# A change to a kernel

A Trainium2 kernel in raw Bass. Each change is traced through the code before it is run; then its result is given, and at the end why.

## The inputs

From the reference program:

~~~python
kernel_name = 'mk_gps_d1_gnn_r32_877eb1'
~~~

The reference program's inputs, by name, type and shape:

~~~text
x: float32 [625, 768]
src: int32 [10625]
dst: int32 [10625]
L0_gnn_W1s: float32 [768, 768]
L0_gnn_b1s: float32 [768]
L0_gnn_W1d: float32 [768, 768]
L0_gnn_b1d: float32 [768]
L0_gnn_attn1: float32 [8, 96]
L0_gnn_ln1_w: float32 [768]
L0_gnn_ln1_b: float32 [768]
L0_gnn_Wos: float32 [768, 768]
L0_gnn_bos: float32 [768]
L0_gnn_Wod: float32 [768, 768]
L0_gnn_bod: float32 [768]
L0_gnn_attno: float32 [1, 768]
L0_gnn_lno_w: float32 [768]
L0_gnn_lno_b: float32 [768]
L0_mix_qkv_w: float32 [2304, 768]
L0_mix_qkv_b: float32 [2304]
L0_mix_proj_w: float32 [768, 768]
L0_mix_proj_b: float32 [768]
L0_mix_proj_mat: float32 [256, 64]
L0_ffn_gate_weight: float32 [8, 768]
L0_ffn_gate_bias: float32 [8]
L0_ffn_w1: float32 [8, 512, 768]
L0_ffn_w2: float32 [8, 768, 512]
L0_ffn_w3: float32 [8, 512, 768]
L0_ffn_sw1: float32 [512, 768]
L0_ffn_sw2: float32 [768, 512]
L0_ffn_sw3: float32 [512, 768]
~~~

## The kernel

This version passes the check below. Parts that the changes do not touch are left out, as marked.

~~~python
from contextlib import ExitStack
import concourse.bass as bass
from concourse import mybir
ACT = mybir.ActivationFunctionType
ALU = mybir.AluOpType
AX = mybir.AxisListType
F32 = mybir.dt.float32
F32R = mybir.dt.float32r
F16 = mybir.dt.float16
I32 = mybir.dt.int32
N = 625
P = 125
T = N // P
D = 768
KC = D // 128
HALF = D // 2
# ... lines 17 to 27 left out
PARTS = ((0, 112), (112, 125))
ROW_PARTS = (((0, 128),),) * 4 + (PARTS,)
HEADS1 = 8
DH1 = D // HEADS1
Z_HEADS = 5
DX = D + HEADS1
# ... lines 34 to 37 left out
ROUTED = EXPERTS - 1
CAP = 128
# ... lines 40 to 42 left out
TREE = N // 2
BL = CAP // 128
JOBS_MIN = -(-2 * N // CAP) // 2 * 2
JOBS = -(-((2 * N + ROUTED * (CAP - 1)) // CAP) // 2) * 2
NB = (JOBS + 2) * BL
# ... lines 48 to 53 left out
def build(nc, x, src, dst, W1s, b1s, W1d, b1d, attn1, ln1_w, ln1_b, Wos, bos, Wod, bod, attno, lno_w,
          lno_b, qkv_wT, qk_bcols, v_brow, proj_wT, proj_b, proj_matT, gate_wT, gate_bias, moe_w, out):
    ctx = ExitStack()
    with ctx:
        def sem(name):
            return ctx.enter_context(nc.semaphore(name))
        def sb(name, shape, dt, stack=ctx):
            return stack.enter_context(nc.sbuf_tensor(name, shape, dt))
        def zone(tensors):
            with ExitStack() as here:
                return [sb(name, shape, dt, here) for name, shape, dt in tensors]
        def dram(name, shape, dt=F32):
            return nc.dram_tensor(name, shape, dt, kind="Internal").ap()
        WL = [DX, D + 1]
        table_src = [dram(f"table_src{l}", (N, WL[l])) for l in range(2)]
        table_dst = [dram(f"table_dst{l}", (N + 1, WL[l])) for l in range(2)]
        HL = [HEADS1, 1]
        dense_logits = [dram(f"dense_logits{l}", (CELLS, HL[l])) for l in range(2)]
        xf_rows = dram("xf_rows", (N, D))
        y_rows = dram("y_rows", (2 * N + 128, D))
        ident = sb("ident", [128, 128], F32)
        iota_i = sb("iota_i", [128, TP], I32)
        iota_h = sb("iota_h", [128, TP], F16)
        edge_i = sb("edge_i", [ET, 2, EP], I32)
# ... lines 78 to 81 left out
        src_i = sb("src_i", [EP, ET], I32)
        dst_i = sb("dst_i", [EP, ET], I32)
        cell_i = sb("cell_i", [EP, ET], I32)
# ... lines 85 to 92 left out
        den = sb("den", [P, T, HEADS1], F32)
        rden = sb("rden", [P, T, HEADS1], F32)
        mix_rden = sb("mix_rden", [P, T, MH], F32)
        qk_bias = sb("qk_bias", [128, 2 * KC], F32)
        cw = sb("cw", [P, T, EXPERTS], F32)
        gate_s = sb("gate_s", [P, T, 8], F32)
        gate_k = sb("gate_k", [P, T, 8], F32)
        gate_r = sb("gate_r", [P, T, 8], F32)
        gate_t = sb("gate_t", [P, T, 8], F32)
        gate_g = sb("gate_g", [P, T, 4], F32)
        gate_b = sb("gate_b", [P, 8], F32)
        gate_w_raw = sb("gate_w_raw", [128, KC, 8], F32)
        gate_w_hi = sb("gate_w_hi", [128, KC, 8], F32R)
        gate_w_lo = sb("gate_w_lo", [128, KC, 8], F32R)
        ones_row = sb("ones_row", [1, P], F32)
        token_i = sb("token_i", [P, T, 2, 2], I32)
        token_f = sb("token_f", [P, T, 2, 2], F32)
        empty_i = sb("empty_i", [128, 1], I32)
        empty_f = sb("empty_f", [128, 1], F32)
        choice = sb("choice", [P, 3, T, 2], F32)
        block_hot = sb("block_hot", [P, 2 * T, NB], F32)
        empty_row = sb("empty_row", [128, NB], F32)
        place = sb("place", [P, T, 8], F32)
        step_f = sb("step_f", [P, T, 8], F32)
        routed = sb("routed", [P, T, 8], F32)
        numbers = sb("numbers", [P, 128], F32)
        job_count = sb("job_count", [P, 8], F32)
        job_end = sb("job_end", [P, 9], F32)
# ... lines 121 to 127 stand in the diff
        lower = sb("lower", [P, P], F32)
        ones = sb("ones", [P, P], F32)
        lst = sb("lst", [128, NB, 4], I32)
        gather_i = sb("gather_i", [128, BL], I32)
        scatter_i = sb("scatter_i", [128, BL], I32)
        counts, rows = zone([("counts", [P, T, N], F32), ("rows", [128, 4, D], F32)])
        (hid,) = zone([("hid", [128, 2, IC, TP], F32R)])
        hid_t, hid_rows, raw4, raw5, y_sb = zone([("hid_t", [128, 2, IC, CAP], F32R), ("hid_rows", [128, INTER], F32),
                                                   ("raw4", [128, PIECE], F32), ("raw5", [128, PIECE], F32), ("y_sb", [128, D], F32)])
        sb("zone_d", [128, T * N + 4 * D], F32)
        raw3, xg = zone([("raw3", [128, PIECE], F32), ("xg", [128, D], F32)])
        _, slot_hot, entries = zone([("under_hot", [128, PIECE], F32), ("slot_hot", [P, 2 * T, 128], F32), ("entries", [P, 2 * T, NB, 3], F32)])
        fs = sb("fs", [P, T, DX], F32)
        (wraw8,) = zone([("wraw8", [128, KC, HALF], F32)])
        xt = sb("xt", [128, T * D], F32)
        xt_v = xt[:, 0:KC * N].rearrange("p (k n) -> p k n", k=KC)
        x2 = xt[0:P, :].rearrange("p (t d) -> p t d", t=T)
        (at,) = zone([("at", [128, 2, KC, TP], F32R)])
        mix_qt, mix_kt, mix_v, mix_kp, mix_kv = zone([
            ("mix_qt", [128, 2, N], F32), ("mix_kt", [128, 2, N], F32), ("mix_v", [P, 2, T, 2, MD + 1], F32),
            ("mix_kp", [P, 2, T, MF], F32), ("mix_kv", [128, 2, 2, MD + 1], F32)])
        de, dl_b, dl_a, dl_c, _, dpt1, tree, elu_o_t, elu_m_t = zone([
            ("de", [P, DE_SLOTS, N], F32), ("dl_b", [128, N * 8], F32), ("dl_a", [128, N * 8], F32), ("dl_c", [128, N * 8], F32),
            ("under_raw", [P, 2 * KC * TP + 4 * KC * HALF + 2 * KC * HALF - DE_SLOTS * N - 3 * N * 8], F32), ("dpt", [P, 4 * N], F32),
            ("tree", [P, TREE * 8], F32), ("elu_o", [P, D], F32), ("elu_m", [P, D], F32)])
        dl1_all = (dl_a, dl_b, dl_c)
        dl1 = tuple(v[0:P, :] for v in dl1_all)
        (atg,) = zone([("atg", [128, 2, KC, CAP], F32R)])
        sb("zone_a", [128, 2 * KC * TP], F32)
        wp0, wp1, wraw0, wraw1, fd_stage = zone([
            ("wp0", [128, 2, KC, HALF], F32R), ("wp1", [128, 2, KC, HALF], F32R),
            ("wraw0", [128, KC, HALF], F32), ("wraw1", [128, KC, HALF], F32), ("fd_stage", [P, T, DX], F32)])
        ring_s, ring_d, hot_s, hot_d = zone([
            ("ring_s", [EP, G, DX], F32), ("ring_d", [EP, G, DX], F32),
            ("hot_s", [EP, G, TP], F16), ("hot_d", [EP, G, TP], F16)])
        _, mix_w, pmt, v_row, mix_out, mix_qp = zone([
            ("under_ring", [P, 2 * G * DX], F32), ("mix_w", [128, 2, KC, 3 * 128], F32),
            ("pmt", [128, MF], F32), ("v_row", [1, D], F32), ("mix_out", [P, T, MH, MD + 1], F32),
            ("mix_qp", [128, 2, 2, N], F32)])
        _, wraw9, wp8, wp9 = zone([
            ("under_ring2", [P, 2 * G * DX], F32), ("wraw9", [128, KC, HALF], F32),
            ("wp8", [128, 2, KC, HALF], F32R), ("wp9", [128, 2, KC, HALF], F32R)])
        wp, wraw = [wp0, wp1] * 4 + [wp8, wp9], [wraw0, wraw1] * 4 + [wraw8, wraw9]
        _, neg = zone([
            ("under_neg", [P, 6 * KC * HALF + T * DX], F32), ("neg", [128, NEG_W], F32)])
        dl2_all, dpt2, elu_o2, elu_m2 = zone([
            ("dl2", [128, T, N], F32), ("dpt2", [P, 4 * N], F32), ("elu_o2", [P, D], F32), ("elu_m2", [P, D], F32)])
        _, gnn, _, xf = zone([
            ("under_gnn", [P, 2 * G * DX], F32), ("gnn", [P, T, D], F32),
            ("under_xf", [P, 6 * 6 * INTER - 2 * G * DX - 2 * T * D], F32), ("xf", [P, T, D], F32)])
# ... lines 178 to 189 stand in the diff
        edge_f_ready, edge_tr_full, idx_ready = sem("edge_f_ready"), sem("edge_tr_full"), sem("idx_ready")
        mix_ones = sem("mix_ones")
        small_loaded = sem("small_loaded")
        rows_loaded = {name: sem("rows_" + name) for name in ("gat1", "ln1", "attn2", "gat2s", "gat2d", "ln2", "proj")}
        ln_var, ln_std, ln_done = sem("ln_var"), sem("ln_std"), sem("ln_done")
        tr_full, tr_hi, tr_lo = sem("tr_full"), sem("tr_hi"), sem("tr_lo")
        raw_loaded = [sem(f"raw_loaded{i}") for i in range(2)]
        w_hi, w_lo = sem("w_hi"), sem("w_lo")
        mm_full, mm_used = sem("mm_full"), sem("mm_used")
        src_written = [sem(f"src_written{l}") for l in range(2)]
        dst_written = [sem(f"dst_written{l}") for l in range(2)]
        pool_turn = sem("pool_turn")
        pool_const = sem("pool_const")
        neg_ready, filled = sem("neg_ready"), [sem(f"filled{l}") for l in range(2)]
        gathered = [sem(f"gathered{j}") for j in range(G)]
        ext_ready, att_scaled = sem("ext_ready"), sem("att_scaled")
        z_ready, mul_ready = [sem(f"z_ready{l}") for l in range(2)], [sem(f"mul_ready{l}") for l in range(2)]
        z_moved = sem("z_moved")
        edge_done = [sem(f"edge_done{l}") for l in range(2)]
        scattered = [sem(f"scattered{w}") for w in range(W)]
        hot_square, hot_d_ready = sem("hot_square"), sem("hot_d_ready")
        hot_ready, hot_used, counts_ready = sem("hot_ready"), sem("hot_used"), sem("counts_ready")
        dl_loaded = [[sem(f"dl_loaded{l}_{i}") for i in range((3, T)[l])] for l in range(2)]
        max_ready = [sem(f"max_ready{l}") for l in range(2)]
        exp_ready = [sem(f"exp_ready{l}") for l in range(2)]
        probs_ready = [sem(f"probs_ready{l}") for l in range(2)]
        pt_full = [sem(f"pt_full{l}") for l in range(2)]
        pt_copied = [sem(f"pt_copied{l}") for l in range(2)]
        agg_full = [sem(f"agg_full{l}") for l in range(2)]
        elu_min = [sem(f"elu_min{l}") for l in range(2)]
        elu_max = [sem(f"elu_max{l}") for l in range(2)]
        elu_exp = [sem(f"elu_exp{l}") for l in range(2)]
        out_ready = [sem(f"out_ready{l}") for l in range(2)]
        mixc_loaded = sem("mixc_loaded")
        mixw_loaded = [sem(f"mixw_loaded{i}") for i in range(2)]
        mix_full, mix_used = sem("mix_full"), sem("mix_used")
        mixr_done = sem("mixr_done")
        mixo_done = sem("mixo_done")
        xagain_loaded = sem("xagain_loaded")
        gate_full, gate_exp, gate_done = sem("gate_full"), sem("gate_exp"), sem("gate_done")
        gw_hi, gw_lo = sem("gw_hi"), sem("gw_lo")
        eraw_loaded = [sem(f"eraw_loaded{i}") for i in range(6)]
        dispatch_const, xf_stored = sem("dispatch_const"), sem("xf_stored")
        routed_ready, place_full, place_read = sem("routed_ready"), sem("place_full"), sem("place_read")
        jobs_ready, entries_ready, list_full, list_ready = (sem(n) for n in ("jobs_ready", "entries_ready", "list_full", "list_ready"))
        landed = sem("landed")
        gather_i_ready, scatter_i_ready = sem("gather_i_ready"), sem("scatter_i_ready")
        xg_loaded, ht_full = sem("xg_loaded"), sem("ht_full")
        tg_full, tg_hi, tg_lo, w1_used = sem("tg_full"), sem("tg_hi"), sem("tg_lo"), sem("w1_used")
        y_loaded = [sem(f"y_loaded{t}") for t in range(T)]
        sum_done = sem("sum_done")
        up_hi, up_lo, w2_hi, w2_lo = (sem(n) for n in ("up_hi", "up_lo", "w2_hi", "w2_lo"))
        up_full, silu_done, hid_f, hid_hi, hid_lo = (sem(n) for n in
            ("up_full", "silu_done", "hid_f", "hid_hi", "hid_lo"))
        down_full, down_used = sem("down_full"), sem("down_used")
        out_stored = sem("out_stored")
        step = sem("step")
        astep = sem("astep")
        def pt_psum(u):
            return ps[0:P, 2 * (u % 2):2 * (u % 2) + 2, :].rearrange("p a b -> p (a b)")[:, 512 - 4 * P:512 + P]
        z_ps = ps[:, 7, 0:Z_HEADS * DH1]
        att_ps = ps[:, 6:8, :].rearrange("p a b -> p (a b)")[:, 1024 - D:1024]
        def tr_psum(n, t):
            if n == 0:
                b = 2 * ((t + 2) % 4)
            elif n == 1:
                b = 6
            else:
                b = 2 * (t % 2) if n == 3 else 4
            return (ps[:, b:b + 2, :].rearrange("p a b -> p (a b)")[:, 512 - 4 * P:512 + 2 * P]
                    .rearrange("p (k n) -> p k n", k=KC))
        def first(g):
            return isinstance(g, int) and g == 0
        def jobs(eng, start, body, finish):
            start()
            for g in range(2):
                body(g)
            with eng.Fori(1, JOBS_MIN // 2) as m:
                for parity in range(2):
                    body(2 * m + parity)
            eng.wait_ge(jobs_ready, 1)
            count = eng.value_load(jobs_i[0:1, 0:1], min_val=JOBS_MIN, max_val=JOBS)
            with eng.Fori(JOBS_MIN // 2, JOBS // 2) as m:
# ... lines 273 to 275 left out
            finish(eng.value_load(jobs_i[0:1, 1:2], min_val=JOBS_MIN - 1, max_val=JOBS - 1))
        def tg_psum():
            return (ps[:, 2:4, :].rearrange("p a b -> p (a b)")[:, 1024 - D:1024]
# ... lines 279 to 286 left out
        cell_rows = [[dense_logits[l][t * P * N:(t * P + 128) * N, :].rearrange("(p s) h -> p (s h)", p=128) for t in range(T)]
# ... lines 288 to 299 left out
        def row(v):
            return v.rearrange("(a d) -> a d", a=1).to_broadcast([128, D])
        @block.sync
        def _(sp):
            for t in range(T):
                for a, b in ROW_PARTS[t]:
                    sp.dma_start(b1_all[a:b, t, :], x[t * P + a:t * P + b, :]).then_inc(x_loaded[t], 16)
# ... lines 307 to 320 left out
            sp.dma_start(gate_b[:, :], gate_bias.rearrange("(a d) -> a d", a=1).to_broadcast([P, 8])).then_inc(small_loaded, 16)
# ... lines 322 to 329 left out
            def store_table(l, n):
                table, rows_of, written = ((table_src[l], fs, src_written[l]), (table_dst[l], fd_stage, dst_written[l]))[n]
                for t in range(T):
# ... lines 333 to 336 left out
                    if n == 1 and t == 0:
                        sp.dma_start(table[N:N + 1, :], rows_of[0:1, 0, 0:WL[l]]).then_inc(written, 16)
            def load_logits(l):
# ... lines 340 to 344 left out
                for c in range(T):
                    if l == 1:
                        sp.dma_start(dl2_all[:, c, :], cell_rows[l][c]).then_inc(dl_loaded[l][c], 16)
# ... lines 348 to 407 left out
                    store_xf()
                if q >= 4:
                    sp.wait_ge(up_lo, q - 3)
                load_piece(ROUTED, q, q % 4)
            def load_pieces(g, qs):
                at_job = slice(g, g + 1) if isinstance(g, int) else bass.ds(g, 1)
                e = sp.value_load(job_expert[0:1, at_job], min_val=0, max_val=ROUTED)
                for q in qs:
                    if q >= 4:
                        if not first(g):
                            sp.wait_ge(w2_lo, 2 * g + q - 3)
                    elif not first(g):
                        sp.wait_ge(up_lo, 4 * g + q + 1)
                    elif q < 2:
                        sp.wait_ge(w2_lo, q + 1)
                    else:
                        sp.wait_ge(up_lo, q + 1)
                    load_piece(e, q, q)
            def load_job(g):
                load_pieces(g + 1, range(4))
                load_pieces(g, (4, 5))
            sp.wait_ge(jobs_ready, 1)
            load_pieces(0, range(4))
            sp.wait_ge(down_full, 10)
            load_job(0)
            with sp.Fori(1, JOBS_MIN) as g:
                load_job(g)
            count = sp.value_load(jobs_i[0:1, 0:1], min_val=JOBS_MIN, max_val=JOBS)
# ... lines 436 to 448 stand in the diff
        @block.gpsimd
        def _(pool):
            pool.memset(ident[:, :], 0.0).then_inc(const_ready, 1)
            pool.wait_ge(const_ready, 1)
            pool.affine_select(out=ident[:, :], in_=ident[:, :], compare_op=ALU.not_equal, fill=1.0, base=0,
                               pattern=[[-1, 128]], channel_multiplier=1).then_inc(const_ready, 1)
            pool.iota(iota_i[:, :], pattern=[[1, TP]], base=0, channel_multiplier=0).then_inc(const_ready, 1)
            pool.memset(eps_ln[:, :], LN_EPS).then_inc(const_ready, 1)
            pool.iota(edge_i[:, 0, :], pattern=[[1, EP]], base=0, channel_multiplier=0)
            pool.iota(edge_i[:, 1, :], pattern=[[0, EP]], base=N, channel_multiplier=0).then_inc(pads_ready, 1)
            pool.memset(neg[:, :], NEG).then_inc(neg_ready, 1)
            pool.memset(ones[:, :], 1.0)
            pool.memset(lower[:, :], 1.0).then_inc(pool_const, 1)
            pool.wait_ge(pool_const, 1)
            pool.iota(empty_i[:, :], pattern=[[0, 1]], base=2 * N + 1, channel_multiplier=1)
            pool.iota(token_i[:, :, :, 0], pattern=[[P, T], [0, 2]], base=0, channel_multiplier=1)
            pool.iota(token_i[:, :, :, 1], pattern=[[2 * P, T], [1, 2]], base=1, channel_multiplier=2).then_inc(dispatch_const, 1)
            pool.affine_select(out=lower[:, :], in_=lower[:, :], compare_op=ALU.is_gt, fill=0.0, base=0,
                               pattern=[[1, P]], channel_multiplier=-1).then_inc(dispatch_const, 1)
            def edges(l):
                def edge_rows(t):
                    return slice(0, EP if t < ET - 1 else LAST_ROWS)
                def gather_src(t):
                    j, p = t % G, edge_rows(t)
                    pool.indirect_dma_start(
                        out=ring_s[p, j, 0:WL[l]], out_offset=None, in_=table_src[l],
                        in_offset=bass.IndirectOffsetOnAxis(ap=src_i[p, t:t + 1], axis=0)).then_inc(gathered[j], 16)
                def gather_dst(t):
# ... lines 477 to 513 left out
            def scatter_rows(g):
                if not first(g):
                    pool.wait_ge(landed, 16 * g)
# ... lines 517 to 520 left out
                pool.indirect_dma_start(
                    out=y_rows, out_offset=bass.IndirectOffsetOnAxis(ap=scatter_i[:, 0:1], axis=0),
                    in_=y_sb[:, :], in_offset=None).then_inc(landed, 16)
# ... lines 524 to 539 left out
        def _(act):
            ticks = [0]
            def after(ins):
                ticks[0] += 1
                ins.then_inc(astep, 1)
                act.wait_ge(astep, ticks[0])
# ... lines 546 to 569 left out
            act.dma_start(cell_fill[0], neg[:, :].unsqueeze(1).to_broadcast([128, fills[0], NEG_W])).then_inc(filled[0], 16)
            weights_hi([1])
            weights_hi([2, 3])
            act.dma_start(cell_fill[1], neg[:, :].unsqueeze(1).to_broadcast([128, fills[1], NEG_W])).then_inc(filled[1], 16)
# ... lines 574 to 595 left out
            for c in range(T):
                act.copy(counts[:, c, 0:512], ps[0:P, c, :])
                b, o = (5, c * 113) if c < 4 else (6, 0)
                last = act.copy(counts[:, c, 512:N], ps[0:P, b, o:o + 113])
            last.then_inc(counts_ready, 1)
            def dense(l):
                H = HL[l]
                pt = dpt1 if l == 0 else dpt2
                def exps(u):
# ... lines 605 to 611 left out
                    else:
                        o = i = dl2[:, c, :]
                    act.activation(o, i, ACT.Exp, bias=mxv[:, c, h:h + 1]).then_inc(exp_ready[l], 1)
                def copy_probs(v):
# ... lines 616 to 619 left out
                    act.copy(pt[:, m * N:(m + 1) * N], pt_psum(v)).then_inc(pt_copied[l], 1)
# ... lines 621 to 755 left out
        def _(dve):
            ticks = [0]
            def after(ins):
                ticks[0] += 1
                ins.then_inc(step, 1)
                dve.wait_ge(step, ticks[0])
# ... lines 762 to 769 left out
            def normalise(t, src, dst):
                return dve.tensor_scalar(dst, src, mv[:, t, 0:1], rstd[:, t:t + 1], ALU.subtract, ALU.mult)
            def normalise_rows(t, v):
                after(dve.scalar_tensor_tensor(out=v, in0=v, scalar=mv[:, t, 0:1], in1=rows[0:P, 0, :],
                                               op0=ALU.subtract, op1=ALU.mult))
                return dve.scalar_tensor_tensor(out=v, in0=v, scalar=rstd[:, t:t + 1], in1=rows[0:P, 1, :],
                                                op0=ALU.mult, op1=ALU.add)
# ... lines 777 to 785 left out
            def products_out(q, dest, bias_row, name, attention=False, tiles=range(T)):
                h = q % 2
                dve.wait_ge(rows_loaded[name], 48 if name == "gat1" else 16)
                for t in tiles:
                    u = 5 * q + t
                    dve.wait_ge(mm_full, u + 1)
                    dve.tensor_tensor(dest[:, t, h * HALF:(h + 1) * HALF], ps[0:P, u % 4, 0:HALF],
                                      rows[0:P, bias_row, h * HALF:(h + 1) * HALF], ALU.add).then_inc(mm_used, 1)
                    if attention:
                        dve.wait_ge(mm_used, u + 1)
                        heads = HL[q // 4]
                        DH = D // heads
                        for a in range(heads * h // 2, heads * (h + 1) // 2):
                            part = slice(a * DH, (a + 1) * DH)
                            last = dve.tensor_tensor_reduce(elu_o_t[:, part], dest[:, t, part], rows[0:P, 2, part], 0.2, 0.0,
                                                            ALU.mult, ALU.add, dest[:, t, D + a:D + a + 1])
                        if h == 1:
                            last.then_inc(ext_ready, 1)
            for t in range(T + 3):
                if t < T:
                    dve.wait_ge(x_loaded[t], 16 * len(ROW_PARTS[t]))
# ... lines 807 to 831 left out
            dve.tensor_scalar(dst_bias[:, :], dst_f[:, :], -0.25, None, ALU.mult)
            dve.scalar_tensor_tensor(out=cell_i[:, :], in0=dst_f[:, :], scalar=float(N), in1=src_f[:, :],
                                     op0=ALU.mult, op1=ALU.add).then_inc(idx_ready, 1)
            dve.wait_ge(dispatch_const, 2)
            dve.tensor_copy(numbers[:, :], iota_i[0:P, 0:128])
# ... lines 837 to 843 left out
            def scale_attention(l):
                dve.wait_ge(ext_ready, (2 * l + 2) * T)
                dve.tensor_scalar((rows[:, 2, :], att_ps)[l], rows[:, 2, :], 0.8, None, ALU.mult).then_inc(att_scaled, 1)
            def landed_rows(l, t):
                dve.wait_ge(gathered[t % G], gathers(l, t))
            def edge_sum(l, t):
                j = t % G
                dve.tensor_tensor(ring_s[:, j, 0:WL[l]], ring_s[:, j, 0:WL[l]], ring_d[:, j, 0:WL[l]], ALU.add).then_inc(z_ready[l], 1)
            def edges_first():
                def hot(t):
                    if t >= G:
                        dve.wait_ge(hot_used, t - G + 1)
                    dve.tensor_scalar(hot_s[:, t % G, :], iota_h[:, :], src_f[:, t:t + 1], None, ALU.is_equal).then_inc(hot_ready, 1)
# ... lines 857 to 859 left out
                def summed(t):
                    landed_rows(0, t)
                    v = ring_s[:, t % G, Z:DX]
                    dve.tensor_tensor(v, v, ring_d[:, t % G, Z:DX], ALU.add)
                    dve.wait_ge(z_moved, t + 1)
                    dve.tensor_tensor(z_ps, z_ps, ring_s[:, t % G, 0:Z], ALU.add).then_inc(z_ready[0], 1)
                def weigh(t):
                    dve.wait_ge(z_ready[0], t + 1)
                    o = by_head(ring_d[:, t % G, :])
                    dve.scalar_tensor_tensor(out=o[:, 0:Z_HEADS, 0:DH1], in0=z_ps.rearrange("p (h d) -> p h d", d=DH1), scalar=0.0,
                                             in1=rows[:, 2, 0:Z].rearrange("p (h d) -> p h d", d=DH1), op0=ALU.max, op1=ALU.mult)
                    dve.scalar_tensor_tensor(out=o[:, Z_HEADS:HEADS1, 0:DH1],
                                             in0=ring_s[:, t % G, Z:D].rearrange("p (h d) -> p h d", d=DH1), scalar=0.0,
                                             in1=rows[:, 2, Z:D].rearrange("p (h d) -> p h d", d=DH1), op0=ALU.max, op1=ALU.mult)
                    dve.tensor_copy(o[:, :, DH1:DH1 + 1], ring_s[:, t % G, D:DX].unsqueeze(2)).then_inc(mul_ready[0], 1)
                def heads(t):
                    dve.wait_ge(mul_ready[0], t + 1)
                    dve.tensor_reduce(logits[:, t, :], by_head(ring_d[:, t % G, :]), AX.X, ALU.add).then_inc(edge_done[0], 1)
# ... lines 878 to 888 left out
            def edges_second():
                def weigh(t):
                    dve.wait_ge(z_ready[1], t + 1)
                    j = t % G
                    dve.scalar_tensor_tensor(out=ring_d[:, j, 0:D], in0=ring_s[:, j, 0:D], scalar=0.0, in1=att_ps,
                                             op0=ALU.max, op1=ALU.mult, accum_out=head_sum[:, t % 2, 0:1]).then_inc(mul_ready[1], 1)
                def total(t):
                    dve.wait_ge(mul_ready[1], t + 1)
                    dve.tensor_tensor(logits[:, t, 0:1], head_sum[:, t % 2, 0:1], ring_s[:, t % G, D:D + 1], ALU.add).then_inc(edge_done[1], 1)
# ... lines 898 to 912 left out
            def divide(t):
                dve.tensor_tensor(b1[:, t, :].rearrange("p (h d) -> p h d", d=MD), mix_out[:, t, :, 0:MD],
                                  mix_rden[:, t, :].unsqueeze(2).to_broadcast([P, MH, MD]), ALU.mult).then_inc(mixo_done, 1)
            def project(i):
# ... lines 917 to 927 left out
                elif i < PROJ_STEPS:
# ... lines 929 to 932 left out
                    dve.tensor_tensor(x2[:, t, q * HALF:(q + 1) * HALF], ps[0:P, u % 4, 0:HALF],
                                      b1[:, t, q * HALF:(q + 1) * HALF], ALU.add).then_inc(mm_used, 1)
            edges_first()
            def dense(l):
                H = HL[l]
                DH = D // H
                elu_o, elu_m = elu_o_t[:, :], elu_m_t[:, :]
                def maxima(c):
                    dve.wait_ge(dl_loaded[l][c], 16)
                    after(dve.tensor_reduce(mxv[:, c, 0:1], dl2[:, c:c + 1, :], AX.X, ALU.max))
# ... lines 943 to 951 left out
                def joined(c):
                    w = TREE * 8 // 8
                    after(dve.tensor_copy(tree[:, w:w + 8], dl1[c % 3][:, 2 * TREE * 8:N * 8]))
                    after(dve.tensor_reduce(mxv[:, c, :], tree[:, 0:w + 8].rearrange("p (s h) -> p h s", h=H), AX.X, ALU.max))
                    negate(c)
                def negate(c):
                    dve.tensor_scalar(mxv[:, c, 0:H], mxv[:, c, 0:H], -1.0, None, ALU.mult).then_inc(max_ready[l], 1)
                def probs(u):
                    c, h = divmod(u, H)
                    dve.wait_ge(exp_ready[l], u + 1)
                    e = de[:, u % DE_SLOTS, :] if l == 0 else dl2[:, c, :]
                    dve.tensor_tensor_reduce(e, e, counts[:, c, :], 1.0, 0.0, ALU.mult, ALU.add,
# ... lines 964 to 976 left out
                for u in range(H * T + OUT_LAG + 2):
# ... lines 978 to 989 left out
                    if rest == 0 and 1 <= c <= T:
# ... lines 991 to 996 left out
                        for b in range(2):
                            last = dve.tensor_tensor(
                                elu_o[:, b * HALF:(b + 1) * HALF].rearrange("p (h d) -> p h d", d=DH),
                                pv[:, b, :].rearrange("p (h d) -> p h d", d=DH),
                                rden[:, c, 4 * b:4 * b + 4].unsqueeze(2).to_broadcast([P, 4, DH]), ALU.mult)
                        after(last)
                        dve.tensor_scalar(elu_m, elu_o, 0.0, None, ALU.min).then_inc(elu_min[l], 1)
                        dve.scalar_tensor_tensor(out=elu_o, in0=elu_o, scalar=0.0, in1=b1[:, c, :],
                                                 op0=ALU.max, op1=ALU.add).then_inc(elu_max[l], 1)
# ... lines 1006 to 1008 left out
                    if rest == 0 and 1 <= c <= T:
# ... lines 1010 to 1012 left out
                        dve.scalar_tensor_tensor(out=b1[:, c, :], in0=elu_m, scalar=-1.0, in1=elu_o,
                                                 op0=ALU.add, op1=ALU.add).then_inc(out_ready[l], 1)
# ... lines 1015 to 1025 left out
            def second():
                dve.wait_ge(mm_used, 50)
                dve.memset(at[:, :, :, N:TP].bitcast(F32), 0.0)
# ... lines 1029 to 1031 left out
                for c in range(T + 1):
                    if c < T:
                        dve.wait_ge(agg_full[1], c + 1)
                        pv = ps[0:P, 4 + 2 * (c % 2):6 + 2 * (c % 2), 0:HALF]
                        dve.tensor_scalar(elu_m2[:, :].rearrange("p (a d) -> p a d", a=2), pv, rden[:, c, 0:1], 0.0,
                                          ALU.mult, ALU.min).then_inc(elu_min[1], 1)
                    if c >= 1:
                        o = gnn[:, c - 1, :]
                        ln_rstd(2, c - 1)
                        after(dve.scalar_tensor_tensor(out=o, in0=o, scalar=mv[:, c - 1, 0:1], in1=rows[0:P, 0, :],
                                                       op0=ALU.subtract, op1=ALU.mult))
                        after(dve.scalar_tensor_tensor(out=x2[:, c - 1, :], in0=o, scalar=rstd[:, c - 1:c], in1=x2[:, c - 1, :],
                                                       op0=ALU.mult, op1=ALU.add))
                        ln_stats(c - 1, x2[:, c - 1, :])
                    if c >= 3:
                        transposed_lo(3, c - 3)
                    if c < T:
                        dve.wait_ge(elu_exp[1], c + 1)
                        dve.wait_ge(elu_max[1], c + 1)
                        dve.scalar_tensor_tensor(out=gnn[:, c, :], in0=elu_m2[:, :], scalar=-1.0, in1=elu_o2[:, :],
                                                 op0=ALU.add, op1=ALU.add).then_inc(out_ready[1], 1)
                        dve.wait_ge(out_ready[1], c + 1)
                        ln_stats(c, gnn[:, c, :])
                    if c >= 1:
                        ln_rstd(3, c - 1)
                        normalise(c - 1, x2[:, c - 1, :], xf[:, c - 1, :]).then_inc(ln_done, 1)
# ... lines 1058 to 1089 left out
            split_lo(None, (2, 3))
            def cmp(o, a, b, op):
                after(dve.tensor_tensor(o, a, b, op))
            dve.wait_ge(gate_exp, 1)
            after(dve.tensor_scalar(gate_s[:, :, :], gate_s[:, :, :], 1.0, None, ALU.add))
            after(dve.reciprocal(gate_s[:, :, :], gate_s[:, :, :]))
            after(dve.tensor_tensor(gate_k[:, :, :], gate_s[:, :, :], gate_b[:, :].unsqueeze(1).to_broadcast([P, T, 8]), ALU.add))
            pairs = gate_k[:, :, :].rearrange("p t (g e) -> p t g e", e=2)
            after(dve.tensor_tensor(gate_g[:, :, :], pairs[:, :, :, 0], pairs[:, :, :, 1], ALU.add))
            def ranks(score, n):
                after(dve.memset(gate_r[:, :, 0:n], 0.0))
                for i in range(n):
                    o = score[:, :, i:i + 1]
                    if i > 0:
                        dve.tensor_tensor(gate_t[:, :, 0:i], o.to_broadcast([P, T, i]), score[:, :, 0:i], ALU.is_gt)
                    if i + 1 < n:
                        dve.tensor_tensor(gate_t[:, :, i + 1:n], o.to_broadcast([P, T, n - i - 1]), score[:, :, i + 1:n], ALU.is_ge)
                    after(dve.memset(gate_t[:, :, i:i + 1], 0.0))
                    after(dve.tensor_tensor(gate_r[:, :, 0:n], gate_r[:, :, 0:n], gate_t[:, :, 0:n], ALU.add))
            ranks(gate_g, 4)
            after(dve.tensor_scalar(gate_t[:, :, 0:4], gate_r[:, :, 0:4], 2.0, -BIG, ALU.is_ge, ALU.mult))
            gt2 = gate_t[:, :, 0:4].unsqueeze(3).to_broadcast([P, T, 4, 2])
            after(dve.tensor_tensor(pairs, pairs, gt2, ALU.add))
            ranks(gate_k, 8)
            after(dve.tensor_scalar(gate_t[:, :, :], gate_r[:, :, :], 2.0, None, ALU.is_lt))
            after(dve.tensor_tensor(gate_s[:, :, :], gate_s[:, :, :], gate_t[:, :, :], ALU.mult))
            after(dve.tensor_reduce(gate_g[:, :, 0:1].rearrange("p t a -> p (t a)"), gate_s[:, :, :], AX.X, ALU.add))
            after(dve.tensor_scalar(gate_g[:, :, 0:1], gate_g[:, :, 0:1], 1e-6, None, ALU.add))
# ... lines 1118 to 1125 stand in the diff
                entry(j, cw[:, :, 0:8], choice[:, 2, :, j])
            after(dve.memset(before[:, 0, :], 0.0))
            def places():
                dve.wait_ge(place_full, 1)
                dve.tensor_copy(place[:, :, :], ps[0:P, 3, 320:360].rearrange("p (t e) -> p t e", t=T))
                dve.tensor_copy(step_f[:, :, :], ps[0:P, 3, 360:400].rearrange("p (t e) -> p t e", t=T)).then_inc(place_read, 1)
                dve.wait_ge(place_read, 1)
                for t in range(T):
                    after(dve.tensor_tensor(before[:, t + 1, :], before[:, t, :], step_f[:, t, :], ALU.add))
                after(dve.tensor_scalar(job_count[:, :], before[:, T, :], 0.0, None, ALU.is_gt))
                for m in range(CAP, N, CAP):
                    after(dve.scalar_tensor_tensor(out=job_count[:, :], in0=before[:, T, :], scalar=float(m),
                                                   in1=job_count[:, :], op0=ALU.is_gt, op1=ALU.add))
                after(dve.memset(job_end[:, 0:1], 0.0))
                for e in range(ROUTED):
                    after(dve.tensor_tensor(job_end[:, e + 1:e + 2], job_end[:, e:e + 1], job_count[:, e:e + 1], ALU.add))
                after(dve.tensor_tensor(job_cmp[:, :, :], numbers[:, 0:JOBS + 1].unsqueeze(2).to_broadcast([P, JOBS + 1, 8]),
                                        job_end[:, 1:9].unsqueeze(1).to_broadcast([P, JOBS + 1, 8]), ALU.is_ge))
# ... lines 1144 to 1149 stand in the diff
                after(dve.tensor_scalar(blocks_f[:, :, :], place[:, :, :], 128.0, None, ALU.is_ge))
                for m in range(256, N, 128):
                    after(dve.scalar_tensor_tensor(out=blocks_f[:, :, :], in0=place[:, :, :], scalar=float(m),
                                                   in1=blocks_f[:, :, :], op0=ALU.is_ge, op1=ALU.add))
                dve.scalar_tensor_tensor(out=place[:, :, :], in0=blocks_f[:, :, :], scalar=-128.0, in1=place[:, :, :],
                                         op0=ALU.mult, op1=ALU.add)
                after(dve.tensor_tensor(list_block[:, :, :], list_block[:, :, :], blocks_f[:, :, :], ALU.add))
                for j in range(2):
                    entry(j, place[:, :, :], choice[:, 0, :, j])
                    entry(j, list_block[:, :, :], choice[:, 1, :, j])
                def of_choice(c, width):
                    return choice[:, c, :, :].rearrange("p t j -> p (t j)").unsqueeze(2).to_broadcast([P, 2 * T, width])
                dve.tensor_tensor(slot_hot[:, :, :], numbers[:, :].unsqueeze(1).to_broadcast([P, 2 * T, 128]), of_choice(0, 128), ALU.is_equal)
                after(dve.tensor_tensor(block_hot[:, :, :], numbers[:, 0:NB].unsqueeze(1).to_broadcast([P, 2 * T, NB]), of_choice(1, NB), ALU.is_equal))
                for c in range(3):
                    v = (of_choice(2, NB) if c == 2 else
                         token_f[:, :, :, c].rearrange("p t j -> p (t j)").unsqueeze(2).to_broadcast([P, 2 * T, NB]))
                    last = dve.tensor_tensor(entries[:, :, :, c], block_hot[:, :, :], v, ALU.mult)
                last.then_inc(entries_ready, 1)
            def read_list():
                dve.wait_ge(list_full, 1)
                v = ps[:, 3, 400:400 + 3 * NB].rearrange("p (b c) -> p b c", c=3)
                dve.tensor_copy(lst[:, :, 0], v[:, :, 0])
                dve.tensor_copy(lst[:, :, 2].bitcast(F32), v[:, :, 2])
                after(dve.tensor_scalar(empty_row[:, :], v[:, :, 1], 0.0, empty_f[:, 0:1], ALU.is_equal, ALU.mult))
                dve.scalar_tensor_tensor(out=lst[:, :, 1], in0=v[:, :, 1], scalar=-1.0, in1=empty_row[:, :],
                                         op0=ALU.add, op1=ALU.add).then_inc(list_ready, 1)
            dve.wait_ge(xf_stored, 16 * len(PARTS) * T)
            split_lo(None, (4, 5))
            for j in range(IC):
                a = 4 * (j % 2) + 2
                dve.wait_ge(silu_done, j + 1)
                dve.tensor_tensor(silu[:, j % 2, 0:314], silu[:, j % 2, 0:314], ps[:, a, 0:314], ALU.mult)
                dve.tensor_tensor(silu[:, j % 2, 314:TP], silu[:, j % 2, 314:TP], ps[:, a + 1, 0:312], ALU.mult).then_inc(hid_f, 1)
# ... lines 1184 to 1190 left out
            for u in range(10):
# ... lines 1192 to 1195 left out
                dve.tensor_tensor(x2[:, t, h * HALF:(h + 1) * HALF], x2[:, t, h * HALF:(h + 1) * HALF],
                                  ps[0:P, down_bank(u), 0:HALF], ALU.add).then_inc(down_used, 1)
            def tokens_lo(g):
                dve.wait_ge(tg_hi, g + 1)
                dve.tensor_tensor(atg[:, 1, :, :], tg_psum(), atg[:, 0, :, :].bitcast(F32), ALU.subtract).then_inc(tg_lo, 1)
            def hidden_lo(g):
                dve.wait_ge(hid_hi, g + IC + 1)
                dve.tensor_tensor(hid_t[:, 1, :, :], ps[:, HT_BANK, :].rearrange("p (j n) -> p j n", j=IC),
                                  hid_t[:, 0, :, :].bitcast(F32), ALU.subtract).then_inc(hid_lo, 1)
            def weighted(g):
                if not first(g):
                    dve.wait_ge(landed, 16 * g)
                w = lst[:, bass.ds(g, 1), 2].bitcast(F32)
                for h in range(2):
                    dve.wait_ge(down_full, 2 * g + h + 11)
                    dve.tensor_scalar(y_sb[:, h * HALF:(h + 1) * HALF], ps[:, DOWN_BANKS[h], 0:HALF], w, None, ALU.mult).then_inc(down_used, 1)
            def start():
                tokens_lo(0)
            def body(g):
                if not first(g):
                    hidden_lo(g - 1)
                split_lo(g + 1, (0, 1))
                dve.wait_ge(silu_done, g + IC + 1)
                if not first(g):
                    dve.wait_ge(ht_full, g)
                dve.tensor_tensor(hid_rows[:, :], silu[:, 0, 0:INTER], ps[:, 1, :], ALU.mult).then_inc(hid_f, 1)
                tokens_lo(g + 1)
                split_lo(g + 1, (2, 3))
                if not first(g):
                    weighted(g - 1)
                split_lo(g, (4, 5))
            def finish(last):
# ... lines 1228 to 1239 stand in the diff
                pe.matmul(o, lt(0), r(0), start=start, stop=False)
                pe.matmul(o, lt(0), r(1), start=False, stop=False)
                return pe.matmul(o, lt(1), r(0), start=False, stop=stop)
            def transposes(n, t, src):
                if n == 2:
                    pe.wait_ge(mixo_done, t + 1)
                else:
                    pe.wait_ge(ln_done, (n - (n == 3)) * T + t + 1)
                back = (4, 1, 1, 2)[n]
                if t >= back:
                    pe.wait_ge(tr_lo, n * T + t - back + 1)
                elif n == 1:
                    pe.wait_ge(elu_min[0], 4)
                elif n == 3:
                    pe.wait_ge(pt_copied[1], T)
                for k in range(KC):
                    last = pe.transpose(tr_psum(n, t)[:, k, :], src[:, t, k * 128:(k + 1) * 128], ident[0:P, 0:P])
                last.then_inc(tr_full, 1)
            def products(q, n, tiles=range(T)):
                pe.wait_ge(w_lo, q + 1)
                for t in tiles:
                    pe.wait_ge(tr_lo, n * T + t + 1)
                    u = 5 * q + t
                    if u >= 4:
                        pe.wait_ge(mm_used, u - 3)
                    if q >= 8:
                        for r in (3, 1):
                            pe.matmul(ps[0:P, u % 4, 0:HALF], ones_row[:, :], rows[0:1, r, (q - 8) * HALF:(q - 7) * HALF],
# ... lines 1268 to 1287 left out
            cbanks = [(c, 0, 0, 512) for c in range(T)] + [(5 if c < 4 else 6, c * 113 if c < 4 else 0, 512, N) for c in range(T)]
# ... lines 1289 to 1298 left out
            def dense(l):
                H = HL[l]
                DH = D // H
                pt = dpt1 if l == 0 else dpt2
                for u in range(H * T + AGG_LAG):
                    if u < H * T:
# ... lines 1305 to 1308 left out
                        e = de[:, u % DE_SLOTS, :] if l == 0 else dl2[:, c, :]
# ... lines 1310 to 1315 left out
                    if v >= 0:
# ... lines 1317 to 1321 left out
                        for part in range(1 if H > 1 else 2):
# ... lines 1323 to 1325 left out
                            for s in range(T):
                                last = pe.matmul(o, pt[:, m * N + s * P:m * N + (s + 1) * P], fs[:, s, col:col + w],
# ... lines 1328 to 1414 left out
            w2v = [we[:, 4 + s, :].rearrange("p (k d) -> p k d", d=D) for s in range(2)]
            pe.wait_ge(up_lo, 4)
            for j in range(IC):
# ... lines 1418 to 1430 left out
                if j == 1:
                    pe.wait_ge(hid_f, 1)
                    pe.wait_ge(dispatch_const, 2)
                    pe.wait_ge(routed_ready, 1)
                    rt = routed[:, :, :].rearrange("p t e -> p (t e)")
# ... lines 1436 to 1513 left out
MIX_COLS = ((0, 313), (313, N))
# ... lines 1515 to 1525 left out
def lay_out(inputs):
# ... lines 1527 to 1533 left out
    g['qk_bcols'] = a['L0_mix_qkv_b'][:2 * D].reshape(2 * KC, 128).T
    g['v_brow'] = a['L0_mix_qkv_b'][2 * D:].reshape(1, D)
# ... lines 1536 to 1548 left out
def kernel(**inputs):
# ... lines 1550 to 1560 left out
    args['out'] = nc.dram_tensor("out_0_dram", (N, D), _mybir.dt.from_np(_np.dtype('float32')), kind="ExternalOutput").ap()
# ... lines 1562 to 1564 left out
~~~

## The check

Each version is built for the chip and then run in the instruction-level simulator with its race detector on. The run must end, and the outputs must be finite and agree with the reference within bounds. A version can fail by a data race, a semaphore race, a deadlock, NaN or inf, wrong values, a read of memory that it has not written, or a refusal by the build. The simulator fills memory that was never written with NaN and refuses most reads of bytes that still belong to an earlier tile.

## Change 1, to the kernel above

~~~diff
--- before.py
+++ after.py
@@ -121,7 +121,7 @@
         job_cmp = sb("job_cmp", [P, JOBS + 1, 8], F32)
         job_expert_f = sb("job_expert_f", [P, JOBS + 1], F32)
         job_expert = sb("job_expert", [P, JOBS + 1], I32)
-        jobs_i = sb("jobs_i", [P, 2], I32)
+        jobs_i = sb("jobs_i", [P, 3], I32)
         blocks_f = sb("blocks_f", [P, T, 8], F32)
         list_block = sb("list_block", [P, T, 8], F32)
         before = sb("before", [P, T + 1, 8], F32)
@@ -178,12 +178,13 @@
         (we,) = zone([("we", [128, 6, 6 * INTER], F32R)])
         _, eraw, silu = zone([("under_we", [128, 6 * 6 * INTER], F32), ("eraw", [128, 3, PIECE], F32),
                               ("silu", [128, 2, TP], F32)])
-        (y_in_all,) = zone([("y_in", [128, T, 2, D], F32)])
-        dl2, y_in = dl2_all[0:P], y_in_all[0:P]
+        (y_late_all,) = zone([("y_late", [128, T, D], F32)])
+        dl2 = dl2_all[0:P]
         raws = [eraw[:, 0, :], eraw[:, 1, :], eraw[:, 2, :], raw3[:, :], raw4[:, :], raw5[:, :]]
         sb("zone_c", [128, 6 * 6 * INTER + 3 * PIECE + 2 * TP - T * D], F32)
         b1_all = sb("b1", [128, T, D], F32)
         b1 = b1_all[0:P]
+        y_all = (b1_all, y_late_all)
         ps = ctx.enter_context(nc.psum_tensor("ps", [128, 8, 512], F32))
         x_loaded = [sem(f"x_loaded{t}") for t in range(T)]
         idx_loaded, const_ready, pads_ready = sem("idx_loaded"), sem("const_ready"), sem("pads_ready")
@@ -436,13 +437,18 @@
             with sp.Fori(JOBS_MIN, JOBS) as g:
                 with sp.If(count > g):
                     load_job(g)
+            def load_y(j):
+                for t in range(T):
+                    for a, b in ROW_PARTS[t]:
+                        sp.dma_start(y_all[j][a:b, t, :], y_rows[2 * (P * t + a):2 * (P * t + b), :]
+                                     .rearrange("(p j) d -> p j d", j=2)[:, j, :]).then_inc(y_loaded[t], 16)
+            lower_done = sp.value_load(jobs_i[0:1, 2:3], min_val=-(-N // CAP), max_val=JOBS)
+            sp.wait_ge(landed, 16 * lower_done)
+            load_y(0)
             sp.wait_ge(landed, 16 * count)
+            load_y(1)
             for t in range(T):
-                for a, b in ROW_PARTS[t]:
-                    sp.dma_start(y_in_all[a:b, t, :, :], y_rows[2 * (P * t + a):2 * (P * t + b), :]
-                                 .rearrange("(p j) d -> p j d", j=2)).then_inc(y_loaded[t], 16)
-            for t in range(T):
-                sp.wait_ge(sum_done, 2 * t + 2)
+                sp.wait_ge(sum_done, T + t + 1)
                 for a, b in PARTS:
                     sp.dma_start(out[t * P + a:t * P + b, :], x2[a:b, t, :]).then_inc(out_stored, 16)
             sp.wait_ge(out_stored, 16 * len(PARTS) * T)
@@ -1118,8 +1124,15 @@
             after(dve.reciprocal(gate_g[:, :, 0:1], gate_g[:, :, 0:1]))
             after(dve.tensor_tensor(cw[:, :, 0:8], gate_s[:, :, :], gate_g[:, :, 0:1].to_broadcast([P, T, 8]), ALU.mult))
             dve.tensor_scalar(routed[:, :, :], gate_r[:, :, :], 2.0, None, ALU.is_lt).then_inc(routed_ready, 1)
+            dve.wait_ge(routed_ready, 1)
+            after(dve.scalar_tensor_tensor(out=gate_t[:, :, :], in0=numbers[:, 0:8].unsqueeze(1).to_broadcast([P, T, 8]), scalar=1.0,
+                                           in1=routed[:, :, :], op0=ALU.add, op1=ALU.mult))
+            after(dve.tensor_reduce(gate_g[:, :, 0:1].rearrange("p t a -> p (t a)"), gate_t[:, :, :], AX.X, ALU.max))
+            after(dve.tensor_tensor(gate_t[:, :, :], gate_t[:, :, :], gate_g[:, :, 0:1].to_broadcast([P, T, 8]), ALU.is_equal))
+            after(dve.scalar_tensor_tensor(out=gate_r[:, :, :], in0=routed[:, :, :], scalar=-3.0, in1=gate_t[:, :, :],
+                                           op0=ALU.mult, op1=ALU.add))
             def entry(j, values, o):
-                after(dve.tensor_scalar(step_f[:, :, :], gate_r[:, :, :], float(j), None, ALU.is_equal))
+                after(dve.tensor_scalar(step_f[:, :, :], gate_r[:, :, :], float(j - 3), None, ALU.is_equal))
                 after(dve.tensor_tensor(step_f[:, :, :], step_f[:, :, :], values, ALU.mult))
                 after(dve.tensor_reduce(o, step_f[:, :, :], AX.X, ALU.add))
             for j in range(2):
@@ -1144,6 +1157,7 @@
                 after(dve.tensor_reduce(job_expert_f[:, :], job_cmp[:, :, :], AX.X, ALU.add))
                 dve.tensor_copy(job_expert[:, :], job_expert_f[:, :])
                 dve.tensor_scalar(jobs_i[:, 1:2], job_end[:, 8:9], -1.0, None, ALU.add)
+                dve.tensor_copy(jobs_i[:, 2:3], job_end[:, 7:8])
                 dve.tensor_copy(jobs_i[:, 0:1], job_end[:, 8:9]).then_inc(jobs_ready, 1)
                 after(dve.tensor_tensor(place[:, :, :], place[:, :, :], before[:, 0:T, :], ALU.add))
                 after(dve.tensor_scalar(list_block[:, :, :], job_end[:, 0:8].unsqueeze(1).to_broadcast([P, T, 8]), float(BL), None, ALU.mult))
@@ -1228,12 +1242,12 @@
                 hidden_lo(last)
                 weighted(last)
             jobs(dve, start, body, finish)
-            for t in range(T):
-                dve.wait_ge(y_loaded[t], 16 * len(ROW_PARTS[t]))
-                for j in range(2):
-                    dve.tensor_tensor(x2[:, t, :], x2[:, t, :], y_in[:, t, j, :], ALU.add).then_inc(sum_done, 1)
-                    if j == 0:
-                        dve.wait_ge(sum_done, 2 * t + 1)
+            for j in range(2):
+                for t in range(T):
+                    dve.wait_ge(y_loaded[t], 16 * len(ROW_PARTS[t]) * (j + 1))
+                    if j == 1:
+                        dve.wait_ge(sum_done, t + 1)
+                    dve.tensor_tensor(x2[:, t, :], x2[:, t, :], y_all[j][0:P, t, :], ALU.add).then_inc(sum_done, 1)
         @block.tensor
         def _(pe):
             def mm3(o, lt, r, start, stop):
~~~

### Trace

1. The hunks, in order.
- `jobs_i` grows from `[P, 2]` to `[P, 3]` I32, 4 more bytes per partition.
- Zone c: `y_in` `[128, T, 2, D]` becomes `y_late` `[128, T, D]`, and `y_all = (b1_all, y_late_all)` makes `b1_all` the landing buffer for j = 0.
- sync: one load after `landed >= 16 * count` becomes `load_y(0)` after `16 * lower_done` and `load_y(1)` after `16 * count`. Both increment `y_loaded[t]`. The output wait becomes `sum_done >= T + t + 1`.
- vector, gate: `gate_t`, `gate_g` and `gate_r` are recomputed from `routed`, and `entry` compares with `j - 3`.
- vector, places: `jobs_i[:, 2:3]` is copied from `job_end[:, 7:8]`.
- vector, end: the sum loops run j outside and t inside, reading `y_all[j]`.

2. Do the new gate values select correctly? `gate_t` = (e + 1) * routed. For experts 2 and 5 the nonzero values are 3 and 6, the maximum is 6, and `is_equal` leaves 1 at e = 5. Then `gate_r` = -3 * routed + gate_t gives -3 at e = 2, -2 at e = 5 and 0 elsewhere. `entry` with `float(j - 3)` takes -3 for j = 0 and -2 for j = 1. So j = 0 is the lower expert. Each step is inside `after(...)`, and the first follows `dve.wait_ge(routed_ready, 1)`, so the same-engine reads are ordered. `gate_g` and the old `gate_r` have no later use in the printed lines. `cw` comes from `gate_s` and was written earlier. This closes.

3. Is `lower_done` the right count? `job_end[:, e + 1]` adds the jobs of expert e, so `job_end[:, 7:8]` covers experts 0 to 6. The lower of two distinct experts out of 0..7 is at most 6, so every j = 0 row is written by a job below `lower_done`. The minimum, ceil(625 / 128) = 5, holds, since 625 tokens each have a lower expert in those jobs. The copy into column 2 precedes the copy that carries `.then_inc(jobs_ready, 1)` on the same vector queue, and its source was finished by `after` in the `job_end` loop. sync waits for `jobs_ready` before its value loads. The value closes.

4. Does `landed >= 16 * lower_done` prove that those scatters landed? `scatter_rows(g)` begins with `pool.wait_ge(landed, 16 * g)` for g > 0, so only one scatter is in flight and the count is exact. Later jobs, of expert 7, write rows 2 * token + 1 or padding from 2N on, while `load_y(0)` reads the `[:, j, :]` rows at j = 0. The DRAM rows differ. Whether the detector resolves indirect rows exactly is not shown.

5. Where does `b1_all` lie? Zone tensors are allocated and freed at one base. From the base of zone c come `we` (36 * INTER floats), `eraw` (3 * PIECE) and `silu` (2 * TP), ending at S = 36 * INTER + 3 * PIECE + 2 * TP. The permanent holder is `sb("zone_c", [128, 6 * 6 * INTER + 3 * PIECE + 2 * TP - T * D])`, so it ends at S - T * D. The next line allocates `b1`, T * D = 3840 floats. So `b1` occupies about S - 3840 to S. The `314:TP` piece written from `0:312` gives TP = 626, and `silu` occupies S - 1252 to S. It lies wholly inside `b1`. The rest of `b1` lies over about 2588 floats of the end of `eraw`, in slot 2 if PIECE is at least that.

6. Does the old use of `b1` close safely? `b1` is last used for GNN, mix and projection, before `jobs_ready`. The overlay is intended: `b1` is dead when `eraw` slot 2 and `silu` come alive. The new question is whether `silu` is dead when `load_y(0)` writes `b1`.

7. Last jobs by hand. Suppose count = 14 and expert 7 has 2 jobs, so `lower_done` = 12. sync finishes `load_job(13)`. Its pieces 4 and 5 wait for `w2_lo >= 2 * 13 + 4 - 3 = 27` and 28, which counts the two shared-expert increments plus two for each of jobs 0 to 12. Nothing there waits for job 13's hidden rows. sync then passes `sp.wait_ge(landed, 16 * 12)` once job 11 has landed, and issues the j = 0 DMAs into `b1_all`.

8. What do the other engines do with `silu` then? Vector's body(13) waits for `silu_done >= 13 + IC + 1` and then runs `dve.tensor_tensor(hid_rows[:, :], silu[:, 0, 0:INTER], ps[:, 1, :], ALU.mult)`. Before that, the activation engine writes that `silu` row (its lines are left out, but `silu_done` counts it). Job 13's `split_lo(13, (4, 5))` comes later still in that body. So sync needs neither this read nor the landing of job 13. In floats from S, `silu[:, 0, 0:512]` is -1252 to -740. `b1` tile 3 is about -1536 to -768 and tile 4 about -768 to 0. The t = 3 and t = 4 DMAs write exactly what job 13 reads. Could another wait order them? Between the sync job loop and `load_y(0)` there is only the value load and the `landed` wait, at 12 and not 14. No line orders them.

9. Is the overlap also present for weights? `load_job(13)` issued piece 2 of job 14 through `load_pieces(g + 1, range(4))`, into `raws[2] = eraw[:, 2, :]`, and vector reads it in `split_lo(g + 1, (2, 3))` of body(13). With the likely PIECE of 3072, `b1` covers about its last 2588 floats, so two DMAs write the same bytes unordered. The Trainium skill's "DMA: Bandwidth & Descriptors" states that two DMAs of one issuing queue are not ordered without a completion wait. This is a second conflict of the same kind.

10. Could `lower_done` equal count and hide this? Only if expert 7 receives no token. With 1250 assignments over 8 experts that is unlikely.

11. Is `y_late` safe? It sits at the base of `we`, and `load_y(1)` waits for `landed >= 16 * count`, as the old load did. Space shrinks or grows by 4 bytes. It closes.

12. Is `y_loaded[t]` sound? Vector waits for 16 at j = 0 (32 for t = 4) and twice that at j = 1. `load_y(1)` is issued without waiting for `load_y(0)` to complete, and vector's first wait does not hold it back. So the j = 0 threshold can be filled by increments from the j = 1 DMAs. The skill page on DMA warns of this sharing. It is a semaphore race, but vector meets it after all jobs.

13. Do the sums and output agree? `sum_done` reaches 5 after j = 0, the j = 1 step waits for t + 1, and sync waits for T + t + 1 = 6..10. In-order completion on vector carries this. It closes.

14. Ranking. The early write of `b1` over `silu` and `eraw` comes first and holds on every schedule in which expert 7 has a job. The `y_loaded` semaphore race comes later. Wrong values would follow from the overwrite, but the detector should meet the unordered accesses first. The forecast is a data race in SBUF.

Verdict before the run: it fails with a data race (chance of passing: 4 in 100).

### Result

The version failed with a semaphore race.

~~~text
SemaphoreRace: SP (I-560) increments semaphore 231:y_loaded0 from 16 to 32 and is not ordered after DVE (I-7455)'s wait for it >= 16, which can be met by SP (I-551) (incremented it to 16) and also by this update: on hardware the wait may pass after either.
~~~

## Trying a fix

Step 12 found it: I-7455 is vector's j = 0 wait on `y_loaded0` for 16, I-551 is `load_y(0)`'s increment, I-560 `load_y(1)`'s. The second load must follow vector's first sums. Steps 5 to 8 also require moving `b1_all`'s landing role off `silu`.

~~~diff
--- before.py
+++ after.py
@@ -153,5 +153,5 @@
         dl1_all = (dl_a, dl_b, dl_c)
         dl1 = tuple(v[0:P, :] for v in dl1_all)
-        (atg,) = zone([("atg", [128, 2, KC, CAP], F32R)])
+        atg, y_early_all = zone([("atg", [128, 2, KC, CAP], F32R), ("y_early", [128, T, D], F32)])
         sb("zone_a", [128, 2 * KC * TP], F32)
         wp0, wp1, wraw0, wraw1, fd_stage = zone([
@@ -185,5 +185,5 @@
         b1_all = sb("b1", [128, T, D], F32)
         b1 = b1_all[0:P]
-        y_all = (b1_all, y_late_all)
+        y_all = (y_early_all, y_late_all)
         ps = ctx.enter_context(nc.psum_tensor("ps", [128, 8, 512], F32))
         x_loaded = [sem(f"x_loaded{t}") for t in range(T)]
@@ -447,4 +447,5 @@
             load_y(0)
             sp.wait_ge(landed, 16 * count)
+            sp.wait_ge(sum_done, T)
             load_y(1)
             for t in range(T):
~~~

`sum_done` reaches T only after vector's five j = 0 waits, so every second-load increment follows them; the first load needs nothing from the second, so no deadlock. `y_early` ends at 1536 + 3840 = 5376 floats, inside `zone_a`'s 7512, beside the live `atg`, where `at` is likely dead. Risks: a left-out late use of `at`, or the detector treating the indirect scatters to `y_rows` as covering the j = 0 rows. Chance of passing: 80 in 100.

The patched version passed the check.

The pass confirms that ordering the second load after vector's first sums removes the reported race; the patched version was not run on a chip. The wait adds more order than needed: it gives up the overlap of `load_y(1)` with the j = 0 sums, where a semaphore for each j and each tile t would do. Moving the buffer was not tested alone, so "also require moving" is unproven, and that `at` is dead there rests on left-out lines.

## Why change 1 failed

Where a `>=` wait counts DMA increments, an increment that it does not count must be ordered after that wait, or after the increments it counts; the message applies this rule. Before the change, one load filled each semaphore and vector's wait needed all of it. A chip could be harmed: the Trainium skill's DMA page says that the 16 increments come separately from engines, and that two DMAs sharing a semaphore can fill a count early. DVE could then add stale `b1` bytes to `x2`.

The trace in hindsight. Step 12 found the reported race; step 14 ranked it below a data race called certain.

Steps 7 and 8 hold for the supposed count. Step 10 failed in taking "Only if expert 7 receives no token" as the case that hides the overlap, and step 14 at "holds on every schedule in which expert 7 has a job". In `body(g)`, DVE reads `silu` and runs `split_lo(g + 1, (2, 3))` before `weighted(g - 1)`. So the landing of job L - 1, with L = `lower_done`, implies that job L's `silu` has been read and that piece 2 of job L + 1 has been split. If expert 7 has at most one job, the conflicts of steps 8 and 9 do not arise. The count of 14 with L = 12 was an invented input.

Step 9's "likely PIECE of 3072" does not fit either: `raw5` would then span 4608 to 7680 floats and run into `raw3`, which starts after the 6197 of `zone_d`. PIECE is likely 1536, so `b1` would cover all of slot 2 and about 1050 floats of slot 1.

For two or more expert 7 jobs, the printed lines of the failing version show no ordering. The patched version takes the early rows out of `b1`, so its pass does not show whether this input has such jobs; the job counts are not shown.

To carry over. When one load group becomes two that share completion semaphores, check whether the later group's increments can meet the earlier group's wait. Before calling an early buffer reuse certain, follow what the awaited completion implies through the consumer's program order, and keep faults that depend on input counts apart from those that do not.
